# A change to a kernel

A Trainium2 kernel in raw Bass. Each change is traced through the code before it is run; then its result is given, and at the end why.

## The kernel

This version passes the check below. Parts that the changes do not touch are left out, as marked.

~~~python
from contextlib import ExitStack
import concourse.bass as bass
from concourse import mybir
F32 = mybir.dt.float32
F16 = mybir.dt.float16
BF16 = mybir.dt.bfloat16
I32 = mybir.dt.int32
ALU = mybir.AluOpType
ACT = mybir.ActivationFunctionType
AX_X = mybir.AxisListType.X
AX_XY = mybir.AxisListType.XY
ENGINE = mybir.EngineType
P = 128
WIN = 20
FRONT = 12
SHIFT = 5
BACK = WIN - SHIFT
GROUP = 8
# ... lines 19 to 25 stand in the diff
CHUNK = 512
LN_EPS = 1e-5
BN_EPS = 1e-5
def gnn_resnorm_kernel(nc, x, src, dst, edge_attr, etype, norm, weight, w_comp, bias0,
                       eps, w1, b1, gamma, beta, w2, b2, out):
    N, F = x.shape
    E = src.shape[0]
    B = weight.shape[0]
    R = w_comp.shape[0]
    H = w1.shape[1]
    assert F == P and H == 2 * P and R == 32
    T = -(-E // P)
    U = T // UNIT
    GU = GROUP // UNIT
    COUPLES = U // 2
    FRESH = E - (T - 1) * P
    TQ = T // 4
    assert T == 4 * TQ and T % (GROUP * RING) == 0 and 0 < FRESH <= P
    GROUPS = T // GROUP
# ... lines 45 to 47 left out
    assert WIDES * WIDE <= NP and 4 * WIDE <= 512
    CHUNKS = N // CHUNK
    REST = N - CHUNKS * CHUNK
    CT = CHUNK // P
    assert CHUNKS % 2 == 0 and 0 < REST <= P
# ... lines 53 to 56 left out
    assert TQ == 8 * STEPS and 0 < MOST < TQ - 1 and EVEN < N and 32 * B <= 512
    HIGHS = -(-N // P)
    KEYS = HIGHS * WIN
    FAR = 4096.0
    PAIRS = GROUPS // PAIR
    BLOCKS = PAIRS // BLOCK
    PITCH = HIGHS * BACK + 1
    assert SHIFT <= FRONT <= BACK and PITCH % 2 == 0
    assert PAIR * GROUP * P <= 2048 and KEYS <= 512 and FAR > KEYS and BLOCKS % 2 == 1
    PU = PAIR * GU
    RU = RING * GU
    assert T == U * UNIT and 4 % UNIT == 0
    assert GROUPS == PAIR * PAIRS and PAIRS == BLOCK * BLOCKS and RING == PAIR * BLOCK and BLOCK * SPREAD <= 512
    assert U % 2 == 0 and GU == 4 and 2 * (B + 1) * WIN <= 512
    LOOPED = CHUNKS - 1
    FULLS = CHUNKS * CT
    SIDES = 6
    def done_unit(k):
        return -(-(k + 1) * CHUNK * E // (N * UNIT * P)) + 2
# ... lines 76 to 92 stand in the diff
    RUN_AT = {run[0]: n for n, run in enumerate(RUNS)}
    REACHED.append(LOOPED)
    LAST_RUNS = [(b, REACHED[b] * CT, HIGHS) for b in range(BLOCKS)]
    def run_bank(n):
# ... lines 97 to 109 stand in the diff
    with ExitStack() as ctx:
        def sb(name, shape, dt=F32):
            return ctx.enter_context(nc.sbuf_tensor(name, shape, dt))
        def sem(name):
            return ctx.enter_context(nc.semaphore(name))
        attrs = sb("attrs", [P, 2 * GROUP, F])
        weighted_flat = sb("weighted", [P, 2 * GROUP * B * WIN])
        WIDTHS, STARTS, KEY_WIDTHS = (WIN, BACK), (0, SHIFT), (FRONT, BACK)
        HALF = GROUP // 2
        def weighted_tiles(s, i):
            lo = s * HALF * B * sum(WIDTHS) + i * HALF * B * WIDTHS[0]
            return weighted_flat[:, lo:lo + HALF * B * WIDTHS[i]].rearrange("p (t b n) -> p t b n", b=B, n=WIDTHS[i])
        rows_a = attrs[0:TQ, :, :].rearrange("p (i q) f -> p i q f", q=4)
        rows_b = weighted_flat[0:TQ, :].rearrange("p (i q f) -> p i q f", q=4, f=F)
# ... lines 124 to 131 left out
        src_i = sb("src_i", [P, T], I32)
        rel_t = sb("rel_t", [P, T])
        norm_t = sb("norm_t", [P, T])
        key_t = sb("key_t", [P, T])
        base_row = sb("base_row", [1, GROUPS, 2, GU], I32)
# ... lines 137 to 139 left out
        coef = sb("coef", [P, T, B])
        coef_flat = coef[:, :, :].rearrange("p t b -> p (t b)")
        adj_flat = sb("adj_flat", [P, 2 * HIGHS * SPREAD], F16)
        assert 2 * HIGHS * SPREAD >= 20 * P + 2 * T + 32 * TQ
        adj_ring = adj_flat[:, 0:2 * HIGHS * SPREAD].rearrange("p (s n) -> p s n", s=2)
        assert B * WIDE <= B * F
        dst_t = adj_flat[:, 20 * P:20 * P + 2 * T].bitcast(F32)
        quad_hot = adj_flat[:, 0:16 * P].bitcast(BF16).rearrange("p (s e) -> p s e", s=4)
        quad_rows = adj_flat[0:TQ, 20 * P + 2 * T:20 * P + 2 * T + 32 * TQ]
        etype16_rows = adj_flat[0:TQ, 16 * P:20 * P].rearrange("p (q e) -> p q e", q=4)
        etype_rows = coef_flat[0:TQ, 0:4 * P].bitcast(I32).rearrange("p (q e) -> p q e", q=4)
        high_row, unit_row, step_row = (coef_flat[0:1, (8 + 2 * i) * P:(8 + 2 * i) * P + U] for i in range(3))
        assert U <= 2 * P
        etype_hot_flat = sb("etype_hot", [P, 26 * P])
        assert 26 * P >= N and 52 * P >= KEYRING * UNIT * PITCH
# ... lines 155 to 159 left out
        ident16 = sb("ident16", [P, P], F16)
        iota_key = sb("iota_key", [P, PITCH], F16)
        iota_win = sb("iota_win", [P, WIN])
        iota_wide = sb("iota_wide", [P, WIDE])
        wide_starts = sb("wide_starts", [P, WIDES])
        iota_col = sb("iota_col", [P, 1])
# ... lines 166 to 174 stand in the diff
        beta_col = sb("beta_col", [P, 2])
        b2_col = sb("b2_col", [P, 1])
        eps_col = sb("eps_col", [P, 1])
        one_eps = sb("one_eps", [P, 1])
        sums_flat = sb("sums_flat", [P, (B + 1) * NP + SPREAD])
        sums = sums_flat[:, 0:(B + 1) * NP].rearrange("p (b n) -> p b n", n=NP)
        key_hot = etype_hot_flat[:, 0:KEYRING * UNIT * PITCH // 2].bitcast(F16).rearrange("p (s t n) -> p s t n", t=UNIT, n=PITCH)
# ... lines 182 to 195 stand in the diff
            lo = s * HALF * sum(WIDTHS) + i * HALF * WIDTHS[0]
            return hot_flat[:, lo:lo + HALF * WIDTHS[i]].rearrange("p (t n) -> p t n", n=WIDTHS[i])
        wide_hot_sb = weighted_flat[:, B * F + 2 * H:B * F + 2 * H + WIDE]
        wide_weighted = weighted_flat[:, 0:B * WIDE] \
            .rearrange("p (b n) -> p b n", n=WIDE)
        node_stage = attrs[:, 0:2 * CT, :].rearrange("p (s t) f -> p s t f", s=2)
        layer_stage = attrs[:, 2 * CT:4 * CT, :].rearrange("p (s t) f -> p s (t f)", s=2)
        out_stage = gathered_flat[:, 0:HIGHS * F].rearrange("p (t f) -> p t f", f=F)
# ... lines 204 to 209 stand in the diff
                return sums[:, 2, CHUNK // 2 + c * F // 2:CHUNK // 2 + (c + 1) * F // 2].bitcast(BF16)
            return sums[:, 1 + c // 2, k * CHUNK + c % 2 * (CHUNK // 2):k * CHUNK + (c % 2 + 1) * (CHUNK // 2)].bitcast(BF16)
        def sums_rows(r, first, tiles):
            return sums[:, 3 + 2 * r:5 + 2 * r, first:first + tiles * SPREAD // 2].bitcast(F16)
        def flat_rows(flat, first, tiles):
            return flat[:, first:first + BLOCK * tiles * SPREAD // 2].bitcast(F16).rearrange("p (g n) -> p g n", g=BLOCK)
        RUN_WIDTH, LAST_WIDTH = 2 * CT * SPREAD // 2, (HIGHS - (LOOPED - 1) * CT) * SPREAD // 2
# ... lines 217 to 234 stand in the diff
        relu_stage = sums[:, 2:4, 0:2 * CHUNK].rearrange("p s (j n) -> p s j n", j=2)
        bn_part = sb("bn_part", [P, 2, CHUNKS + 1, 6])
        bn_mv = sb("bn_mv", [P, 2, 2])
# ... lines 238 to 242 left out
        ln_part = sb("ln_part", [P, 2, CT, 6])
        ln_mv = sb("ln_mv", [P, 2, CT, 2])
        ln_std = sb("ln_std", [P, 2, CT])
        ln_rstd = sb("ln_rstd", [P, 2, CT])
        ln_shift = sb("ln_shift", [P, 2, CT])
        psum = ctx.enter_context(nc.psum_tensor("psum", [P, 8, 512], F32))
# ... lines 249 to 256 left out
        def pair_counts(p):
            return adj_ring[:, p % 2, :].rearrange("p (h n) -> p h n", n=SPREAD)
# ... lines 259 to 264 left out
        weights_in = sem("weights_in")
# ... lines 266 to 287 left out
        gather_in = [sem(f"gather_in{i}") for i in range(RU)]
        attrs_in = [sem(f"attrs_in{i}") for i in range(2)]
        hot_ready = sem("hot_ready")
        select_ready = sem("select_ready")
        counts_mm = sem("counts_mm")
        sums_mm = sem("sums_mm")
        added = sem("added")
# ... lines 295 to 300 left out
        parts_ready = sem("parts_ready")
        side_ready = sem("side_ready")
        bases_mm = sem("bases_mm")
# ... lines 304 to 309 left out
        st_var = sem("st_var")
        st_std = sem("st_std")
        st_rstd = sem("st_rstd")
# ... lines 313 to 319 stand in the diff
        nbr_added = sem("nbr_added")
        round_done = [sem(f"round_done{r}") for r in range(2)]
        wide_slot = [sem(f"wide_slot{r}") for r in range(2)]
# ... lines 323 to 365 left out
        def chunk_pipeline(engine, *stages, order=None):
            def step(k, s):
                for lag in order or range(len(stages)):
                    stage = stages[lag]
                    if stage is None or isinstance(k, int) and not 0 <= k - lag <= CHUNKS:
                        continue
                    rest = isinstance(k, int) and k - lag == CHUNKS
# ... lines 373 to 375 left out
            for k in range(whole):
                step(k, k % 2)
            with engine.Fori(whole // 2, CHUNKS // 2) as i:
                for s in range(2):
                    step(i * 2 + s, s)
            for k in range(CHUNKS, CHUNKS + len(stages)):
                step(k, k % 2)
        def chunk_bank(k):
            return 5 if k == CHUNKS else 6
# ... lines 385 to 388 left out
        attr_tiles = edge_attr[0:(T - 1) * P, :].rearrange("(t p) f -> p t f", p=P)
        last_edges = slice(E - P, E)
        @block.sync
        def _(sp):
            for s in range(2):
                sp.sem_inc(x1_out[s], 16)
            def load_rows(rows, ap, signal, spare=None):
# ... lines 396 to 398 left out
                sp.dma_start(rows[TQ - 1:TQ, 0:3, :],
                             ap[(T - 4) * P:(T - 1) * P].rearrange("(t q e) -> t q e", q=3, e=P)).then_inc(signal, 16)
# ... lines 401 to 419 left out
            with sp.If(wide < 1):
                def load_attrs(g):
                    if g >= 2:
                        sp.wait_ge(sums_mm, (g - 1) * GU // 2)
                    lo = g % 2 * GROUP
                    own = GROUP - 1 if g + 1 == GROUPS else GROUP
                    sp.dma_start(attrs[:, lo:lo + own, :],
                                 attr_tiles[:, g * GROUP:g * GROUP + own, :]).then_inc(attrs_in[g % 2], 16)
                    if own < GROUP:
                        sp.dma_start(attrs[:, lo + own, :], edge_attr[last_edges, :]).then_inc(attrs_in[g % 2], 16)
                def store_adjacency(p):
                    sp.wait_ge(counts_added, (p + 1) * (PU - 1))
# ... lines 432 to 438 stand in the diff
                    else:
                        sp.dma_start(target[0:REST, :], rows_of(x, k, REST)).then_inc(rest_back, 16)
                def counts_of(b, first, last):
                    return adjacency[:, b * BLOCK:(b + 1) * BLOCK, first * SPREAD:last * SPREAD]
                def stored(b):
# ... lines 444 to 457 stand in the diff
                    if n >= LASTS:
                        sp.wait_ge(nbr_mm, NRUNS + 1 + n - LASTS + 1)
                    sp.dma_start(last_buffer(n), counts_of(b, first, last)).then_inc(last_in[n % LASTS], 16)
                load_attrs(0)
                load_attrs(1)
# ... lines 463 to 488 stand in the diff
                def load_attr(t, rows):
                    wait_alone(sp, wide_tile[0], t + 1)
                    sp.dma_start(attrs[:, 0, :], rows).then_inc(wide_attr, 16)
                with sp.Fori(0, T - 1) as t:
                    load_attr(t, edge_attr[bass.ds(t * P, P), :])
                load_attr(T - 1, edge_attr[last_edges, :])
# ... lines 495 to 500 left out
                def store_x1(i, k, s, n):
                    wait_alone(sp, x1_ready, (k + 2) * CT + len(tiles_of(n)))
# ... lines 503 to 505 left out
                with sp.Fori(0, CHUNKS // 2 - 1) as i:
# ... lines 507 to 509 left out
                load_x(CHUNKS, 0, REST)
                for s in range(2):
                    store_x1(CHUNKS // 2 - 1, CHUNKS - 2 + s, s, CHUNK)
                store_x1(CHUNKS // 2, CHUNKS, 0, REST)
                sp.wait_ge(x1_out[0], 16 * (CHUNKS // 2 + 2))
                sp.wait_ge(x1_out[1], 16 * (CHUNKS // 2 + 1))
            def store_out(k, s, n):
                wait_alone(sp, out_ready, (k + 2) * CT + len(tiles_of(n)))
                sp.dma_start(rows_of(out, k, n), out_stage[:, bass.ds(k * CT, CT), :] if n == CHUNK
                             else out_stage[0:n, k * CT, :]).then_inc(out_done, 16)
            chunk_pipeline(sp, store_out)
            sp.wait_ge(out_done, 16 * (CHUNKS + 1))
        @block.gpsimd
        def _(pool):
# ... lines 524 to 538 left out
            nc.gpsimd.iota(iota_key[:, :], [[1, PITCH]], base=0, channel_multiplier=0, **IMPRECISE).then_inc(const_ready, 1)
            nc.gpsimd.memset(zero_col[:, :], 0.0).then_inc(const_ready, 1)
            nc.gpsimd.memset(ln_eps_col[:, :], LN_EPS).then_inc(const_ready, 1)
            def gather_unit(u):
                if u >= RU:
                    pool.wait_ge(sums_mm, (u - RU) // 2 + 1)
                for t in range(u * UNIT, (u + 1) * UNIT):
                    pool.indirect_dma_start(
                        gathered[:, t % (RING * GROUP), :], None, x[:, :],
                        bass.IndirectOffsetOnAxis(src_i[:, t:t + 1], 0)).then_inc(gather_in[u % RU], 16)
            pool.wait_ge(src_i_ready, 1)
            for u in range(RU):
                gather_unit(u)
            wide = read_flag(pool, ENGINE.Pool)
            with pool.If(wide < 1):
                for u in range(RU, U):
                    gather_unit(u)
            with pool.Else():
                for s in range(RU):
                    pool.wait_ge(gather_in[s], 16 * UNIT)
                for r, table in enumerate((x, x1_table)):
                    if r == 1:
                        pool.wait_ge(x1_out[0], 16 * (CHUNKS // 2 + 2))
                        pool.wait_ge(x1_out[1], 16 * (CHUNKS // 2 + 1))
                    with pool.Fori(0, T) as t:
# ... lines 564 to 568 left out
        def _(act):
            act.sem_inc(agg_relu, 2)
            act.sem_inc(out_ready, 2 * CT)
# ... lines 572 to 577 left out
            nc.scalar.activation(sums_flat[:, :], zero_col[:, 0:1].to_broadcast([P, (B + 1) * NP + SPREAD]),
                                 ACT.Copy).then_inc(zeroed, 1)
            act.dma_start(bias0_col[:, :], bias0.rearrange("(p a) -> p a", a=1)).then_inc(weights_in, 16)
            act.dma_start(b2_col[:, :], b2.rearrange("(p a) -> p a", a=1)).then_inc(weights_in, 16)
            for col, vec in ((b1_col, b1), (gamma_col, gamma), (beta_col, beta)):
                for j in range(2):
                    act.dma_start(col[:, j:j + 1],
# ... lines 585 to 594 stand in the diff
                                             zero_col[:, 0:1].to_broadcast([P, size]), ACT.Copy)
                if j == GROUP - 1:
                    piece.then_inc(adj_zeroed, 1)
            def copy_counts(u):
                p, j = u // PU, u % PU
                if u % GU == 0:
                    offsets = nc.values_load_multi_w_load_instructions(
                        base_row[0:1, u // GU, 1, :], engines=(ENGINE.Activation,), min_val=0, max_val=SPREAD - WIN,
                        skip_runtime_bounds_check_because="the flag says so")[1]
                    places[:] = offsets
# ... lines 605 to 607 left out
                else:
                    act.wait_ge(counts_copied, u)
                    if u > SIDES:
                        act.wait_ge(counts_added, (u - SIDES) - (u - SIDES) // PU)
                act.wait_ge(counts_mm, u + 1)
                if j == 0:
                    nc.scalar.activation(target[:, :, 0:WIN], counts, ACT.Copy).then_inc(counts_copied, 1)
                else:
                    nc.scalar.activation(side[:, u % SIDES, :].unsqueeze(2), counts[:, :, 0:1],
                                         ACT.Copy).then_inc(side_ready, 1)
                    nc.scalar.activation(target[:, :, bass.ds(places[u % GU] + 1, WIN - 1)], counts[:, :, 1:WIN],
                                         ACT.Copy).then_inc(counts_copied, 1)
            def keep_agg(k, n):
                act.wait_ge(bases_mm, k + 1)
                nc.scalar.activation(chunk_row(0, k)[:, 0:n], psum[:, chunk_bank(k), 0:n], ACT.Relu,
                                     bias=bias0_col[:, 0:1]).then_inc(agg_kept, 1)
            def chunk_deviations(k, n):
                c, rows = len(tiles_of(n)), min(n, P)
                act.wait_ge(st_var, k * CT + c)
                nc.scalar.activation(ln_std[0:rows, k % 2, 0:c], ln_mv[0:rows, k % 2, 0:c, 1], ACT.Sqrt,
                                     bias=ln_eps_col[0:rows, 0:1]).then_inc(st_std, 1)
            def keep_x1_columns(k, n):
                act.wait_ge(x1_back, k + 1)
                nc.scalar.activation(x1_t[:, k * CHUNK:k * CHUNK + n], psum[:, chunk_bank(k), 0:n],
                                     ACT.Copy).then_inc(x1_kept, 1)
            places = [None] * GU
            with act.If(wide < 1):
                act.wait_ge(coef_ready, STEPS)
                for j in range(GROUP):
                    zero_adjacency(0, j)
                for u in range(U):
# ... lines 639 to 645 left out
                    for k in range(LOOPED):
                        if u == FIRST[k] + 4:
                            keep_agg(k, CHUNK)
                        if u == FIRST[k] + 9:
# ... lines 650 to 658 stand in the diff
                for k, n in late_chunks:
                    chunk_deviations(k, n)
                for k, n in late_chunks:
                    keep_x1_columns(k, n)
            def wide_slots(r):
                for s in range(RU):
                    act.wait_ge(gather_in[s], 16 * UNIT)
                with act.Fori(0, T) as t:
# ... lines 667 to 673 left out
            def deviations(r):
                def stage(k, s, n):
                    c, rows = len(tiles_of(n)), min(n, P)
                    act.wait_ge(ln_var[r], k * CT + c)
                    nc.scalar.activation(ln_std[0:rows, s, 0:c], ln_mv[0:rows, s, 0:c, 1], ACT.Sqrt,
                                         bias=ln_eps_col[0:rows, 0:1]).then_inc(ln_std_ready[r], 1)
                return stage
            def keep_x1(k, s, n):
                act.wait_ge(x1_turned, k + 3)
                nc.scalar.activation(x1_t[:, span(k, n)], psum[:, 4 + s, 0:n], ACT.Copy).then_inc(x1_t_ready, 1)
# ... lines 684 to 690 stand in the diff
            act.wait_ge(weights_in, 16 * 12)
            def keep_hidden(k, s, n):
                act.wait_ge(hidden_mm, k + 1)
# ... lines 694 to 705 left out
            def normalise_out(k, s, n):
                act.wait_ge(shift_ready, k + 1)
                for i, rows in tiles_of(n):
                    nc.scalar.activation(out_stage[0:rows, bass.ds(k * CT + i, 1), :].rearrange("p t f -> p (t f)"),
# ... lines 710 to 714 left out
        def _(pe):
# ... lines 716 to 719 left out
            def turn(rows, bank):
                turned_rows = psum[:, bank, 0:T].rearrange("p (t q) -> p q t", q=4)
# ... lines 722 to 738 left out
            for place, col in ((0, base_col), (U, high_col)):
                unit_rows = psum[0:1, 4, place:place + U].rearrange("p (t h) -> p h t", h=2)
# ... lines 741 to 749 left out
            nc.tensor.matmul(psum[0:1, 4, 2 * U:2 * U + 8], ones_col[:, :], beyond[:, :],
                             start=True, stop=True).then_inc(turned, 1)
            def coefficient_products(k):
# ... lines 753 to 759 left out
                tiles = psum[:, 7 - c % 2 * 7, k % 2 * 16 * B:(k % 2 + 1) * 16 * B].rearrange("p (j q b) -> p q j b", q=4, b=B)
# ... lines 761 to 773 left out
            def narrow_sums():
                pe.wait_ge(coef_ready, STEPS)
                def sums_of_unit(u):
                    g, s, w = u // GU, u // GU % 2, u // 2
                    pe.wait_ge(gather_in[u % RU], (u // RU + 1) * 16 * UNIT)
                    if u % GU == 0:
                        pe.wait_ge(attrs_in[s], (g // 2 + (2 if g + 1 == GROUPS else 1)) * 16)
                        pe.wait_ge(select_ready, g + 1)
                    if u % 2 == 0 and w >= 3:
                        pe.wait_ge(added, 2 * (w - 2))
                    ps = unit_psum(u)
                    for i in range(UNIT):
                        nc.tensor.matmul(ps[:, 0:B, STARTS[i]:STARTS[i] + WIDTHS[i]],
                                         gathered[:, (u * UNIT + i) % (RING * GROUP), 0:F],
                                         weighted_tiles(s, i)[:, u % GU, :, :],
                                         start=(i == 0), stop=(i == UNIT - 1))
                    for i in range(UNIT):
                        j = (u * UNIT + i) % GROUP
                        last = nc.tensor.matmul(ps[:, B, STARTS[i]:STARTS[i] + WIDTHS[i]], attrs[:, s * GROUP + j, :],
                                                hot_tiles(s, i)[:, u % GU, :],
                                                start=(i == 0), stop=(i == UNIT - 1))
                    if u % 2:
                        last.then_inc(sums_mm, 1)
                def counts_of_unit(u):
# ... lines 798 to 800 left out
                    for i in range(UNIT):
                        source = key_hot[:, u % KEYRING, i, 0:HIGHS * KEY_WIDTHS[i]].rearrange("p (h n) -> p h n", h=HIGHS)
                        for lo, hi in ((0, FRONT), (FRONT, WIN)):
                            if STARTS[i] < hi and lo < STARTS[i] + KEY_WIDTHS[i]:
                                lo = max(lo, STARTS[i])
                                last = nc.tensor.matmul(adj_counts(u)[:, :, lo:hi], low_hot[:, u % KEYRING, i, :],
                                                        source[:, :, lo - STARTS[i]:hi - STARTS[i]],
                                                        start=(i == 0), stop=(i == UNIT - 1 and hi == WIN))
                    last.then_inc(counts_mm, 1)
                def bases(k, n, first, last):
                    bank = psum[:, chunk_bank(k), 0:n]
                    for b in range(first, last):
                        product = nc.tensor.matmul(bank, w_base[:, b, :], sums[:, b, k * CHUNK:k * CHUNK + n],
                                                   start=(b == 0), stop=(b == B - 1))
                    if last == B:
                        product.then_inc(bases_mm, 1)
# ... lines 817 to 822 left out
                def turn_norm(k, n):
                    pe.wait_ge(st_norm, k * CT + len(tiles_of(n)))
# ... lines 825 to 827 left out
                    last.then_inc(x1_back, 1)
                def block_products(bank, buffer, first, last):
                    counts = buffer.rearrange("p g (h n) -> p g h n", n=SPREAD)
                    for h in range(first, last):
                        k, i = h // CT, h % CT
                        rows = REST if k == CHUNKS else P
                        for c in range(3):
                            product = nc.tensor.matmul(psum[:, bank, 0:BLOCK * SPREAD],
                                                       x1_part(k, c)[0:rows, i * F:(i + 1) * F],
                                                       counts[0:rows, :, h - first, :], start=(h == first and c == 0),
# ... lines 838 to 845 stand in the diff
                        pe.wait_ge(nbr_added, BLOCK * (before[-1] + 1))
# ... lines 847 to 853 stand in the diff
                    for k in range(LOOPED):
                        step = u - FIRST[k]
                        if step == 0:
                            pe.wait_ge(added, done_unit(k))
                            own_bank = [m for m in range(runs_before(u // 2)) if run_bank(m) == 6]
                            if own_bank:
                                pe.wait_ge(nbr_added, BLOCK * (own_bank[-1] + 1))
                        if 0 <= step < 4:
                            bases(k, CHUNK, 2 * step, 2 * step + 2)
                        if step == 5:
                            turn_back(k, CHUNK)
                        if step == 13:
                            turn_norm(k, CHUNK)
# ... lines 867 to 878 stand in the diff
                turn_norm(CHUNKS, REST)
                pe.wait_ge(parts_ready, CHUNKS + 1)
                for n, (b, first, last) in enumerate(LAST_RUNS):
                    pe.wait_ge(last_in[n % LASTS], 16 * (n // LASTS + 1))
                    if n >= 4:
                        pe.wait_ge(nbr_added, BLOCK * (NRUNS + 1 + n - 3))
                    block_products(n % 4, last_buffer(n), first, last)
            def wide_round(r):
                with pe.Fori(0, T) as t:
# ... lines 888 to 890 left out
                    with pe.Fori(0, WIDES) as w:
                        if r == 0:
                            pe.wait_ge(wide_select, t * WIDES + w + 1)
                            for h in range(B // 4):
                                nc.tensor.matmul(psum[:, h, 0:4 * WIDE], gathered[:, 0, 0:F],
# ... lines 896 to 898 left out
                        else:
                            pe.wait_ge(wide_hot[r], t * WIDES + w + 1)
                            last = nc.tensor.matmul(wide_psum(B), gathered[:, 0, 0:F], wide_hot_sb[:, :],
# ... lines 902 to 908 left out
            def through_bases(k, s, n):
                pe.wait_ge(agg_relu, k + 1)
                for b in range(B):
                    last = nc.tensor.matmul(psum[:, s, 0:n], w_base[:, b, :], sums[:, b, span(k, n)],
# ... lines 913 to 918 left out
            def turn_x1(k, s, n):
                pe.wait_ge(x1_ready, (k + 2) * CT + len(tiles_of(n)))
# ... lines 921 to 927 left out
            with pe.Else():
                wide_round(0)
                pe.wait_ge(round_done[0], 1)
                pe.wait_ge(weights_in, 16 * 12)
                chunk_pipeline(pe, through_bases, turn_agg, turn_x1)
                wide_round(1)
            pe.wait_ge(weights_in, 16 * 12)
# ... lines 935 to 950 left out
            def turn_out(k, s, n):
                pe.wait_ge(out_t_ready, k + 3)
                pe.wait_ge(out_ready, k * CT + CT)
# ... lines 954 to 956 left out
        def _(dve):
            steps = [0]
            def link(instruction):
                steps[0] += 1
                instruction.then_inc(prep, 1)
                dve.wait_ge(prep, steps[0])
# ... lines 963 to 966 left out
            dve.sem_inc(x1_ready, 2 * CT)
# ... lines 968 to 974 left out
            nc.vector.tensor_copy(src_i[:, :], psum[:, 0, 0:T]).then_inc(src_i_ready, 1)
# ... lines 976 to 1031 left out
            def weight_hot(g, s):
# ... lines 1033 to 1038 left out
                last.then_inc(select_ready, 1)
# ... lines 1040 to 1043 left out
            nc.vector.tensor_copy(norm_t[:, :], psum[:, 0, 0:T]).then_inc(norm_ready, 1)
# ... lines 1045 to 1104 left out
            def keys_hot(u):
                if u >= KEYRING:
                    dve.wait_ge(counts_mm, u - KEYRING + 1)
# ... lines 1108 to 1115 left out
            def chunk_residual(k, n):
# ... lines 1117 to 1128 left out
                dve.wait_ge(st_stats, k * CT + c)
# ... lines 1130 to 1141 left out
            def chunk_split(k, n, half):
# ... lines 1143 to 1145 left out
                if half == 0:
                    dve.wait_ge(st_norm, k * CT + c)
# ... lines 1148 to 1150 left out
                else:
# ... lines 1152 to 1154 left out
                    nc.vector.tensor_tensor(part[2], rest, part[1], ALU.subtract).then_inc(parts_ready, 1)
            def chunk_own(k, n):
                dve.wait_ge(x1_kept, k + 1)
# ... lines 1158 to 1160 left out
            def block_bases(b):
                return nc.values_load_multi_w_load_instructions(
                    base_row[0:1, :, 0, :].rearrange("p (g h) j -> p g h j", h=PAIR)[:, b * BLOCK:(b + 1) * BLOCK, 0, 0],
                    engines=(ENGINE.DVE,), min_val=0,
                    max_val=N - 1, skip_runtime_bounds_check_because="bases are node numbers")[1]
            def add_block(n, bank, firsts):
                dve.wait_ge(nbr_mm, n + 1)
                for j in range(BLOCK):
                    window = sums_flat[:, bass.ds(firsts[j] + B * NP, SPREAD)]
                    if BLOCK * n + j:
                        dve.wait_ge(nbr_added, BLOCK * n + j)
                    nc.vector.tensor_tensor(window, psum[:, bank, j * SPREAD:(j + 1) * SPREAD], window,
                                            ALU.add).then_inc(nbr_added, 1)
            def narrow_sums():
                for u in range(KEYRING - 1):
                    keys_hot(u)
                def shared_column(u, share):
# ... lines 1178 to 1183 left out
                    nc.vector.tensor_tensor(shared, side[:, u % SIDES, :].unsqueeze(2), shared, ALU.add).then_inc(counts_added, 1)
                waiting = []
                for w in range(COUPLES):
                    g = 2 * w // GU
                    if w % 2 == 0:
                        places = nc.values_load_multi_w_load_instructions(
                            base_row[0:1, g, :, :].rearrange("p h j -> p (h j)"), engines=(ENGINE.DVE,), min_val=0,
# ... lines 1191 to 1196 stand in the diff
                    for k in range(LOOPED):
                        if w == FIRST[k] // 2 + 9:
                            dve.wait_ge(own_added, k + 1)
                    for j in range(2):
                        u = 2 * w + j
                        window = sums[:, :, bass.ds(places[u % GU], WIN)]
# ... lines 1203 to 1216 stand in the diff
                    waiting = [(2 * w + j, shares[(2 * w + j) % GU]) for j in range(2)]
                    for k in range(LOOPED):
                        if w == FIRST[k] // 2 + 3:
                            chunk_residual(k, CHUNK)
                        if w == FIRST[k] // 2 + 5:
                            chunk_norm(k, CHUNK)
                            chunk_split(k, CHUNK, 0)
                        if w == FIRST[k] // 2 + 6:
                            chunk_split(k, CHUNK, 1)
                        if w == FIRST[k] // 2 + 8:
                            dve.wait_ge(added, 2 * w + 2)
                            dve.wait_ge(nbr_added, BLOCK * runs_before(w))
                            chunk_own(k, CHUNK)
                    if w % 2 == 1 and g + 2 < GROUPS:
# ... lines 1231 to 1235 left out
                dve.wait_ge(added, U)
                if COUPLES - 1 in RUN_AT:
                    add_block(RUN_AT[COUPLES - 1], run_bank(RUN_AT[COUPLES - 1]), block_bases(RUNS[-1][1]))
                late_chunks = ((CHUNKS - 1, CHUNK), (CHUNKS, REST))
# ... lines 1240 to 1245 left out
                add_block(NRUNS, 7, block_bases(BLOCKS - 1))
                dve.wait_ge(nbr_added, BLOCK * (NRUNS + 1))
                for k, n in late_chunks:
                    chunk_own(k, n)
                dve.wait_ge(own_added, CHUNKS + 1)
                for n, (b, first, last) in enumerate(LAST_RUNS):
                    add_block(NRUNS + 1 + n, n % 4, block_bases(b))
                dve.wait_ge(nbr_added, BLOCK * (NRUNS + 1 + BLOCKS))
            def wide_round(r):
                adds = 2 if r == 0 else 1
                with dve.Fori(0, T) as t:
# ... lines 1257 to 1276 left out
                dve.wait_ge(wide_add[r], T * WIDES * adds + 1)
                dve.sem_inc(round_done[r], 1)
            def statistics(r, k, s, n, source):
                for i, rows in tiles_of(n):
                    nc.vector.bn_stats(ln_part[0:rows, s, i, :], source(i, rows)).then_inc(ln_stats[r], 1)
                wait_alone(dve, ln_stats[r], k * CT + len(tiles_of(n)))
# ... lines 1283 to 1292 left out
            def first_residual(k, s, n):
# ... lines 1294 to 1298 left out
                nc.vector.tensor_tensor(node_stage[0:rows, s, 0:c, :],
                                        psum[0:rows, 2 + s, 0:c * P].rearrange("p (t f) -> p t f", f=F),
# ... lines 1301 to 1305 left out
                normalise(0, k, s, n, tile, tile, x1_ready)
            def add_own(k, s, n):
                dve.wait_ge(x1_t_ready, k + 3)
# ... lines 1309 to 1315 stand in the diff
                dve.sem_inc(round_done[1], 1)
            with dve.Else():
                wide_round(0)
                chunk_pipeline(dve, first_residual, first_norm, order=(1, 0))
                chunk_pipeline(dve, add_own)
                dve.wait_ge(own_added, CHUNKS + 1)
# ... lines 1322 to 1328 left out
            dve.wait_ge(bn_step, 2 * (CHUNKS + 1))
# ... lines 1330 to 1346 left out
            def second_shift(k, s, n):
                c, top = len(tiles_of(n)), min(n, P)
                dve.wait_ge(ln_std_ready[1], k + 1)
                dve.wait_ge(out_ready, k * CT + CT)
# ... lines 1351 to 1358 left out
def kernel(**inputs):
# ... lines 1360 to 1365 left out
    for name in _INS:
# ... lines 1367 to 1370 left out
        args.append(nc.dram_tensor(f"in_{name}_dram", a.shape, _mybir.dt.from_np(a.dtype), kind="ExternalInput").ap())
    args.append(nc.dram_tensor("out_0_dram", inputs['x'].shape, _mybir.dt.float32, kind="ExternalOutput").ap())
# ... lines 1373 to 1375 left out
~~~

## The check

Each version is built for the chip and then run in the instruction-level simulator with its race detector on. The run must end, and the outputs must be finite and agree with the reference within bounds. A version can fail by a data race, a semaphore race, a deadlock, NaN or inf, wrong values, a read of memory that it has not written, or a refusal by the build. The simulator fills memory that was never written with NaN and refuses most reads of bytes that still belong to an earlier tile.

## Change 1, to the kernel above

~~~diff
--- before.py
+++ after.py
@@ -19,7 +19,7 @@
 UNIT = 2
 RING = 4
 PAIR = 2
-KEYRING = 4
+KEYRING = 6
 SLOTS = 4
 SPREAD = 144
 BLOCK = 2
@@ -76,17 +76,38 @@
     FIRST = [-(-(done_unit(k) + 4) // 2) * 2 for k in range(LOOPED)]
     STRIDE = done_unit(1) - done_unit(0)
     assert FIRST[-1] + 20 < U and all(done_unit(k) == done_unit(0) + k * STRIDE for k in range(LOOPED))
+    NEARS, FARS, COEFS = 2, 2, 5
+    RUN_TILES = CT * SPREAD
+    FREE_COEF = -(-RUN_TILES // (GROUP * B))
+    LEAD = 3
+    def split_step(k):
+        return (FIRST[k] // 2 + 8) // 2
+    def block_step(b):
+        return BLOCK * PAIR * b + (5 if b < BLOCKS - 2 else 4)
+    def places_for(chunks):
+        places = [(i, split_step(chunks - 1)) for i in range(NEARS)]
+        places += [(NEARS + i, split_step(2)) for i in range(FARS)]
+        if chunks == 1:
+            places = [(NEARS + FARS + i, (i + 1) * FREE_COEF - 2) for i in range(COEFS)] + places
+        return places
     def plan_runs():
-        runs, reached = [], [0] * (BLOCKS - 1)
+        runs, reached, used = [], [0] * (BLOCKS - 1), {}
         for w in range(COUPLES):
             held = any(first - 2 <= 2 * w + 1 <= first + 15 for first in FIRST)
             ready = sum(2 * w >= first + 16 for first in FIRST)
-            best = max((min(2, ready - reached[b]) if w >= 8 * b + 12 else 0, -b) for b in range(BLOCKS - 1))
-            if best[0] <= 0 or held and w % 2:
+            best = max((min(2, ready - reached[b]) if w >= 2 * block_step(b) + (5 if b < BLOCKS - 2 else 6) else 0, -b) for b in range(BLOCKS - 1))
+            if held and w % 2:
                 continue
-            b = -best[1]
-            runs.append((w, b, reached[b], reached[b] + best[0]))
-            reached[b] += best[0]
+            for chunks in range(best[0], 0, -1):
+                b = -best[1]
+                steps = [(max(opens, -(-used.get(place, 0) // 2), block_step(b)), i, place)
+                         for i, (place, opens) in enumerate(places_for(chunks))]
+                step, _, place = min(steps)
+                if 2 * step + 2 + LEAD <= w:
+                    runs.append((w, b, reached[b], reached[b] + chunks, place, step))
+                    reached[b] += chunks
+                    used[place] = w
+                    break
         return runs, reached
     RUNS, REACHED = plan_runs()
     NRUNS = len(RUNS)
@@ -97,13 +118,8 @@
         return 6 + (RUNS[n][0] + 1) % 2
     def runs_before(w):
         return sum(run[0] < w for run in RUNS)
-    def run_ring(n):
-        return 4 if 2 * RUNS[n][0] >= FIRST[2] + 16 else 2
-    RUN_BUF = []
-    for n in range(NRUNS):
-        RUN_BUF.append((RUN_BUF[-1] + 1) % run_ring(n) if n else 0)
     def run_uses(n):
-        return [m for m in range(n) if RUN_BUF[m] == RUN_BUF[n]]
+        return [m for m in range(n) if RUNS[m][4] == RUNS[n][4]]
     assert HIGHS * SPREAD % GROUP == 0
     adjacency = nc.dram_tensor("adjacency", (P, PAIRS, HIGHS * SPREAD), F16, kind="Internal").ap()
     x1_table = nc.dram_tensor("x1_table", (N, F), F32, kind="Internal").ap()
@@ -166,9 +182,6 @@
         own_col = sb("own_col", [P, 1])
         zero_col = sb("zero_col", [P, 1])
         ln_eps_col = sb("ln_eps_col", [P, 1])
-        assert 2 * H <= (T - RING * GROUP) * B
-        w1_sb = coef_flat[:, 0:H]
-        w2_sb = coef_flat[:, H:2 * H].rearrange("p (j o) -> p j o", j=2)
         bias0_col = sb("bias0_col", [P, 1])
         b1_col = sb("b1_col", [P, 2])
         gamma_col = sb("gamma_col", [P, 2])
@@ -182,14 +195,20 @@
         x1_t = sums[:, B - 1, 0:N]
         gathered_flat = sb("gathered_flat", [P, RING * GROUP * (F + P // 2)])
         gathered = gathered_flat[:, 0:RING * GROUP * F].rearrange("p (t f) -> p t f", f=F)
-        low_hot = gathered_flat[:, RING * GROUP * F:RING * GROUP * F + KEYRING * UNIT * P // 2].bitcast(F16) \
+        LOW_AT = KEYRING * UNIT * PITCH // 2
+        assert LOW_AT + KEYRING * UNIT * P // 2 <= 26 * P
+        low_hot = etype_hot_flat[:, LOW_AT:LOW_AT + KEYRING * UNIT * P // 2].bitcast(F16) \
             .rearrange("p (s t n) -> p s t n", t=UNIT, n=P)
-        LOW = RING * GROUP * F + KEYRING * UNIT * P // 2
+        LOW = RING * GROUP * F
+        W_AT = LOW + T
+        SIDE_AT = W_AT + B * F
+        OUT_AT = SIDE_AT + SIDES * HIGHS // 2 + 1
+        assert OUT_AT + 2 * H <= RING * GROUP * (F + P // 2)
         low_t = gathered_flat[:, LOW:LOW + T]
-        w_base = gathered_flat[:, LOW + T:LOW + T + B * F].rearrange("p (b o) -> p b o", b=B)
-        side = gathered_flat[:, LOW + T + B * F:LOW + T + B * F + SIDES * HIGHS // 2].bitcast(F16) \
-            .rearrange("p (s h) -> p s h", h=HIGHS)
-        assert LOW + T + B * F + SIDES * HIGHS // 2 <= RING * GROUP * (F + P // 2)
+        w_base = gathered_flat[:, W_AT:W_AT + B * F].rearrange("p (b o) -> p b o", b=B)
+        side = gathered_flat[:, SIDE_AT:SIDE_AT + SIDES * HIGHS // 2].bitcast(F16).rearrange("p (s h) -> p s h", h=HIGHS)
+        w1_sb = gathered_flat[:, OUT_AT:OUT_AT + H]
+        w2_sb = gathered_flat[:, OUT_AT + H:OUT_AT + 2 * H].rearrange("p (j o) -> p j o", j=2)
         src_slots = sb("src_slots", [P, RING * GROUP], I32)
         hot_flat = sb("hot", [P, 2 * GROUP * WIN])
         def hot_tiles(s, i):
@@ -204,6 +223,8 @@
         x_stage = gathered_flat[:, HIGHS * F:HIGHS * F + 2 * CHUNK].rearrange("p (s t f) -> p s t f", s=2, f=F)
         attrs_flat = attrs[:, :, :].rearrange("p t f -> p (t f)")
         def chunk_row(r, k):
+            if k == CHUNKS - 1 and r == 1:
+                return attrs_flat[:, CHUNK:2 * CHUNK]
             return sums[:, 3 + r, k * CHUNK:(k + 1) * CHUNK] if k < CHUNKS else attrs_flat[:, r * P:(r + 1) * P]
         def x1_part(k, c):
             if k == CHUNKS:
@@ -217,18 +238,23 @@
         assert RUN_WIDTH <= 2 * CHUNK and 2 * RUN_WIDTH <= 3 * CHUNK
         assert all(HIGHS - first <= HIGHS - (LOOPED - 1) * CT for _, first, _ in LAST_RUNS)
         assert 2 * RUN_WIDTH + 2 * LAST_WIDTH <= LOOPED * CHUNK
+        assert 4 * LAST_WIDTH <= T * B and COEFS * RUN_TILES <= T * B
         assert 6 * LAST_WIDTH <= RING * GROUP * F and 2 * LAST_WIDTH <= 2 * GROUP * B * WIN
         assert BLOCK * LOOPED * CT * SPREAD // 2 <= 26 * P
         def run_buffer(n):
-            place = RUN_BUF[n]
-            return sums_rows(place % 2, place // 2 * RUN_WIDTH, (RUNS[n][3] - RUNS[n][2]) * CT)
-        LASTS = 8
+            place, tiles = RUNS[n][4], (RUNS[n][3] - RUNS[n][2]) * CT
+            if place >= NEARS + FARS:
+                return flat_rows(coef_flat, (place - NEARS - FARS) * RUN_TILES, tiles)
+            return sums_rows(place % 2, place // 2 * RUN_WIDTH, tiles)
+        LASTS = 10
         def last_buffer(n):
             tiles, place = LAST_RUNS[n][2] - LAST_RUNS[n][1], n % LASTS
             if place < 4:
                 return sums_rows(place % 2, 2 * RUN_WIDTH + place // 2 * LAST_WIDTH, tiles)
-            if place < 7:
-                return flat_rows(gathered_flat, (place - 4) * 2 * LAST_WIDTH, tiles)
+            if place < 6:
+                return flat_rows(coef_flat, (place - 4) * 2 * LAST_WIDTH, tiles)
+            if place < 9:
+                return flat_rows(gathered_flat, (place - 6) * 2 * LAST_WIDTH, tiles)
             return flat_rows(weighted_flat, 0, tiles)
         row_buffer = flat_rows(etype_hot_flat, 0, LOOPED * CT)
         hidden = sums[:, 0:2, 0:N]
@@ -313,7 +339,7 @@
         st_norm = sem("st_norm")
         x1_back = sem("x1_back")
         x1_kept = sem("x1_kept")
-        run_in = [sem(f"run_in{i}") for i in range(4)]
+        run_in = [sem(f"run_in{i}") for i in range(NEARS + FARS + COEFS)]
         last_in = [sem(f"last_in{i}") for i in range(LASTS)]
         row_in = sem("row_in")
         nbr_mm = sem("nbr_mm")
@@ -432,7 +458,10 @@
                     sp.dma_start(adjacency[:, p:p + 1, :].rearrange("p g n -> p (g n)"),
                                  adj_ring[:, p % 2, :]).then_inc(adj_out[p % 2], 16)
                 def load_rows_of_x(k):
-                    sp.wait_ge(bases_mm, k + 1)
+                    if k < LOOPED:
+                        sp.wait_ge(bases_mm, k + 1)
+                    else:
+                        sp.wait_ge(sums_mm, COUPLES - GU // 2)
                     target = chunk_row(1, k)
                     if k < CHUNKS:
                         sp.dma_start(target.rearrange("p (t f) -> p t f", f=F), rows_of(x, k, CHUNK)).then_inc(rows_back, 16)
@@ -444,14 +473,17 @@
                     for i in range(2):
                         sp.wait_ge(adj_out[i], 16 * (b + 1))
                 def load_run(n):
-                    w, b, first, last = RUNS[n]
+                    w, b, first, last, place, step = RUNS[n]
                     stored(b)
-                    chunks = 3 if run_ring(n) == 4 else last
-                    sp.wait_ge(x1_back, chunks)
-                    sp.wait_ge(parts_ready, chunks)
+                    if place >= NEARS + FARS:
+                        sp.wait_ge(select_ready, (place - NEARS - FARS + 1) * FREE_COEF)
+                    else:
+                        chunks = 3 if place >= NEARS else last - first
+                        sp.wait_ge(x1_back, chunks)
+                        sp.wait_ge(parts_ready, chunks)
                     if run_uses(n):
                         sp.wait_ge(nbr_mm, run_uses(n)[-1] + 1)
-                    sp.dma_start(run_buffer(n), counts_of(b, first * CT, last * CT)).then_inc(run_in[RUN_BUF[n]], 16)
+                    sp.dma_start(run_buffer(n), counts_of(b, first * CT, last * CT)).then_inc(run_in[place], 16)
                 def load_last(n):
                     b, first, last = LAST_RUNS[n]
                     stored(b)
@@ -463,26 +495,27 @@
                 for g in range(GROUPS):
                     if g + 2 < GROUPS:
                         load_attrs(g + 2)
-                    if g % PAIR == PAIR - 1:
-                        store_adjacency(g // PAIR)
+                    for n in range(NRUNS):
+                        if RUNS[n][5] == g:
+                            load_run(n)
                     for k in range(LOOPED):
                         if g == (FIRST[k] + 3) // GU:
                             load_rows_of_x(k)
-                    for w in (2 * g + 3, 2 * g + 4):
-                        if w in RUN_AT:
-                            load_run(RUN_AT[w])
+                    if g % PAIR == PAIR - 1:
+                        store_adjacency(g // PAIR)
                 sp.wait_ge(x1_back, LOOPED)
                 sp.wait_ge(parts_ready, LOOPED)
+                load_rows_of_x(CHUNKS - 1)
+                load_rows_of_x(CHUNKS)
                 for n in range(4):
                     load_last(n)
+                sp.wait_ge(counts_mm, U)
+                stored(BLOCKS - 1)
+                sp.dma_start(row_buffer, counts_of(BLOCKS - 1, 0, LOOPED * CT)).then_inc(row_in, 16)
                 sp.wait_ge(sums_mm, COUPLES)
+                sp.wait_ge(nbr_mm, NRUNS)
                 for n in range(4, LASTS):
                     load_last(n)
-                load_rows_of_x(CHUNKS - 1)
-                load_rows_of_x(CHUNKS)
-                stored(BLOCKS - 1)
-                sp.wait_ge(counts_mm, U)
-                sp.dma_start(row_buffer, counts_of(BLOCKS - 1, 0, LOOPED * CT)).then_inc(row_in, 16)
                 for n in range(LASTS, BLOCKS):
                     load_last(n)
             with sp.Else():
@@ -585,10 +618,9 @@
                                   vec[j * P:(j + 1) * P].rearrange("(p a) -> p a", a=1)).then_inc(weights_in, 16)
             act.dma_start(eps_col[:, :], eps.partition_broadcast(P)).then_inc(weights_in, 16)
             act.dma_start(w_base, weight.rearrange("b i o -> i b o")).then_inc(weights_in, 16)
+            act.dma_start(w1_sb, w1[:, :]).then_inc(weights_in, 16)
+            act.dma_start(w2_sb, w2.rearrange("(j p) o -> p j o", p=P)).then_inc(weights_in, 16)
             wide = read_flag(act, ENGINE.Activation)
-            def load_weights():
-                act.dma_start(w1_sb, w1[:, :]).then_inc(weights_in, 16)
-                act.dma_start(w2_sb, w2.rearrange("(j p) o -> p j o", p=P)).then_inc(weights_in, 16)
             def zero_adjacency(s, j):
                 size = HIGHS * SPREAD // GROUP
                 piece = nc.scalar.activation(adj_ring[:, s, j * size:(j + 1) * size],
@@ -650,9 +682,6 @@
                             chunk_deviations(k, CHUNK)
                         if u == FIRST[k] + 14:
                             keep_x1_columns(k, CHUNK)
-                    if u == U - RU:
-                        act.wait_ge(select_ready, GROUPS - RING)
-                        load_weights()
                 late_chunks = ((CHUNKS - 1, CHUNK), (CHUNKS, REST))
                 for k, n in late_chunks:
                     keep_agg(k, n)
@@ -684,7 +713,6 @@
             with act.If(wide > 0):
                 wide_slots(0)
                 act.wait_ge(round_done[0], 1)
-                load_weights()
                 act.wait_ge(weights_in, 16 * 12)
                 chunk_pipeline(act, relu_agg, deviations(0), keep_x1)
                 wide_slots(1)
@@ -838,8 +866,8 @@
                                                        stop=(h == last - 1 and c == 2))
                     product.then_inc(nbr_mm, 1)
                 def run_products(n):
-                    w, b, first, last = RUNS[n]
-                    pe.wait_ge(run_in[RUN_BUF[n]], 16 * (len(run_uses(n)) + 1))
+                    w, b, first, last, place, step = RUNS[n]
+                    pe.wait_ge(run_in[place], 16 * (len(run_uses(n)) + 1))
                     pe.wait_ge(parts_ready, last)
                     before = [m for m in range(n) if run_bank(m) == run_bank(n)]
                     if before:
@@ -847,7 +875,7 @@
                     if run_bank(n) == 6:
                         pe.wait_ge(x1_kept, last)
                     block_products(run_bank(n), run_buffer(n), first * CT, last * CT)
-                pe.wait_ge(weights_in, 16 * 10)
+                pe.wait_ge(weights_in, 16 * 12)
                 for u in range(U):
                     sums_of_unit(u)
                     counts_of_unit(u)
@@ -867,12 +895,15 @@
                     if u % 2 and u // 2 in RUN_AT:
                         run_products(RUN_AT[u // 2])
                 pe.wait_ge(added, U)
-                pe.wait_ge(nbr_added, BLOCK * NRUNS)
+                own_bank = [m for m in range(NRUNS) if run_bank(m) == 6]
+                if own_bank:
+                    pe.wait_ge(nbr_added, BLOCK * (own_bank[-1] + 1))
                 bases(CHUNKS - 1, CHUNK, 0, B)
                 pe.wait_ge(counts_copied, U)
                 bases(CHUNKS, REST, 0, B)
                 turn_back(CHUNKS - 1, CHUNK)
                 turn_back(CHUNKS, REST)
+                pe.wait_ge(nbr_added, BLOCK * NRUNS)
                 pe.wait_ge(row_in, 16)
                 block_products(7, row_buffer, 0, LOOPED * CT)
                 turn_norm(CHUNKS - 1, CHUNK)
@@ -1191,6 +1222,8 @@
                             max_val=N - 1, skip_runtime_bounds_check_because="bases are node numbers")[1]
                         shares = [nc.s_assert_within(place, 0, SPREAD - WIN, skip_runtime_bounds_check_because=
                                                      "the flag says so") for place in places[GU:2 * GU]]
+                    if w - 1 in RUN_AT:
+                        firsts = block_bases(RUNS[RUN_AT[w - 1]][1])
                     dve.wait_ge(sums_mm, w + 1)
                     if runs_before(w - 1) > runs_before(w - 2):
                         dve.wait_ge(nbr_added, BLOCK * runs_before(w - 1))
@@ -1203,14 +1236,13 @@
                         if u:
                             dve.wait_ge(added, u)
                         nc.vector.tensor_tensor(window, unit_psum(u), window, ALU.add).then_inc(added, 1)
-                    if w - 1 in RUN_AT:
-                        n = RUN_AT[w - 1]
-                        firsts = block_bases(RUNS[n][1])
-                        dve.wait_ge(added, 2 * w + 2)
-                        add_block(n, run_bank(n), firsts)
                     for u in (2 * w + KEYRING - 1, 2 * w + KEYRING):
                         if u < U:
                             keys_hot(u)
+                    if w - 1 in RUN_AT:
+                        n = RUN_AT[w - 1]
+                        dve.wait_ge(added, 2 * w + 2)
+                        add_block(n, run_bank(n), firsts)
                     for u, share in waiting:
                         if u % PU:
                             shared_column(u, share)
@@ -1309,7 +1341,7 @@
                 total = sums[:, B, span(k, n)]
                 nc.vector.scalar_tensor_tensor(total, x1_t[:, span(k, n)], one_eps[:, 0:1], total,
                                                ALU.mult, ALU.add).then_inc(own_added, 1)
-            dve.wait_ge(weights_in, 16 * 10)
+            dve.wait_ge(weights_in, 16 * 12)
             link(nc.vector.tensor_scalar(one_eps[:, :], eps_col[:, :], 1.0, None, ALU.add))
             with dve.If(wide < 1):
                 narrow_sums()
~~~

### Trace

1. Inventory, in diff order.
- KEYRING goes 4→6, so key_hot and low_hot have six slots.
- plan_runs gives each run a place and an SP step, with new places in coef_flat. run_ring and RUN_BUF go.
- w1_sb and w2_sb move from coef_flat to gathered_flat. low_hot moves from gathered_flat to etype_hot_flat. low_t, w_base and side shift.
- `chunk_row(1, CHUNKS-1)` moves to attrs_flat[512:1024].
- LASTS goes 8→10, with two last buffers in coef_flat. run_in goes 4→9 semaphores.
- SP gets a new order and new waits. ACT issues the w1/w2 DMAs early. PE and DVE wait for 16*12 on weights_in.
- PE's tail waits only for bank 6 before the late bases.
- DVE loads firsts early and issues add_block after keys_hot.

2. Sizes.
- bases runs 2*step..2*step+2 for four steps, so B=8.
- KEYS<=512 gives HIGHS<=25. An even CHUNKS with the old fit of 2*RUN_WIDTH+2*LAST_WIDTH in LOOPED*CHUNK gives CHUNKS=6, HIGHS=25, LOOPED=5.
- RUN_WIDTH=576 and LAST_WIDTH=9*72=648.
- T=32*BLOCKS with BLOCKS odd. The new assert 5*576=2880<=8T needs T>=360; OUT_AT+512=5708+T<=6144 needs T<=436. T=416 fits both, but T=352 would fail the first. E is not printed. The constants fit T=416 closely (the old gathered_flat use is 6123 of 6144), so T=416 is taken: U=208, COUPLES=104, BLOCKS=13, GROUPS=52.

3. Space.
- PITCH=376 and LOW_AT=6*376=2256; low_hot ends at 2256+768=3024<=3328.
- gathered_flat: low_t 4096..4512, w_base ..5536, side 75 floats, OUT_AT=5612, end 6124<=6144.
- Coef last buffers need 4*648=2592<=3328.
- No new SBUF tensor is added, and seven semaphores are a small growth.

4. row_buffer covers 2880 floats of etype_hot_flat, part of low_hot included. Its DMA follows `sp.wait_ge(counts_mm, U)`, and both rings are read only by the count matmuls that precede it. The first keys (five units now) reach further into etype_hot_flat. PE has finished its coefficient products before those coefs exist. How DVE learns this stands in left-out lines, and the old ring already wrote the start of the tensor.

5. The key ring. Couple w writes u=2w+5 and 2w+6, and `dve.wait_ge(counts_mm, u - KEYRING + 1)` asks for 2w and 2w+1. The old ring asked 2w+3-3=2w and 2w+1: identical. PE has issued unit 2w before sums_mm reaches w+1, so nothing circles.

6. Runs in coef. Place i covers floats 576i..576i+575, which is 9 groups of 64. SP waits select_ready>=9(i+1), so those groups' weight_hot has completed. A one-chunk run fills BLOCK*4*72=576 exactly, and these places are offered only for chunks==1. The last buffers over the same floats come after `sp.wait_ge(sums_mm, COUPLES)` and `sp.wait_ge(nbr_mm, NRUNS)`.

7. Runs in sums. Near places cover columns 0..575 of rows 3–4 or 5–6: one chunk uses 0..287, two use 0..575, and the waits ask x1_back and parts_ready for 1 or 2 chunks. Far places cover 576..1151 and wait for 3. Reuse waits nbr_mm of the previous use, and each place has its own run_in, so no two DMAs share a semaphore in flight.

8. Does the plan meet the LAST_RUNS assert (each block at least 4 chunks)? With E/N near 17, FIRST is about 40,74,108,142,176 and ready rises at w=28,45,62,79,96. By hand: w=28 takes b0 in coef 0 (step 7); w=33 b1 (step 14); w=34 b2 near 0; w=40 b3. Later, w=79 and 80 give b8 two chunks each, w=81–86 bring b0–b5 to 4, w=88 and 90 do b9, w=92 and 94 finish b6 and b7, w=96 and 97 do b10, and w=102 and 103 do b11 (step 48, 2*48+5=101<=102). All reach 4.

9. Can SP's new order deadlock? At step g it waits sums_mm 2(g+1), with attrs for couples up to 2g+5 available. stored(b) at step 4b+5 needs stores issued at 4b+1 and 4b+3. Splits finish at couple FIRST/2+6, inside 2g+5 for g=split_step. Reuse at step>=ceil(w/2) needs couple w<=2g. Conversely PE at couple w needs step<=(w-5)/2; the store at step-1 needs DVE only to couple 2*step<=w-5. b=11 steps at 48, after the store at 47. No cycle appears.

10. add_block later on DVE. PE's same-bank run at w+2 needs the add in couple w+1, whose keys_hot asks unit 2w+2; PE has issued it. At step==0, a bank 6 run at couple FIRST/2-1 would circle, but `held and w % 2` excludes it. The next couple waits `nbr_added, BLOCK * runs_before(w - 1)` before touching sums, and chunk_own still follows the add. firsts is loaded for the same condition that uses it.

11. chunk_row in attrs. Floats 512..1023 are tiles 4..7 of slot 0. Group 51 is in slot 1; group 50 ends at sums_mm=102, which is `COUPLES - GU // 2`. REST rows in 128..255 of slot 0 have the same guard. rows_back keeps its order of k.

12. PE tail. bases(5) writes bank 6 after the last bank 6 add; chunk CHUNKS uses bank 5 after counts_copied U. Bank 7 gets the row product only after `nbr_added, BLOCK * NRUNS`. turn_back's bank is left out, but in the loop it already runs alongside bank 7 runs. Row b<B reads are apart from add_block's row B.

13. Weights. Twelve DMAs now arrive early and the printed waits ask the full 192. Any left-out wait at 160 is not visible. The early targets start at float 5612, away from gather floats 0..4095.

14. LASTS. Places 6..8 reach 3888<4096, after sums_mm COUPLES. n=10 waits nbr_mm NRUNS+2, that is last run 0 done. SP needs nothing from PE's last products before places 4..9 load.

15. The wide path: x_stage covers 3200..4223 and now overlaps low_t from 4096. Whether wide rounds read low_t is left out, and the narrow run never uses x_stage.

16. Weighing. No printed line yields a fault. The riskiest new access is the run DMA into coef_flat, closed by `sp.wait_ge(select_ready, (place - NEARS - FARS + 1) * FREE_COEF)`. Residual risk lies in T and in left-out lines. A pass is forecast.

Verdict before the run: it passes the check (chance of passing: 80 in 100).

### Result

The version failed with a data race.

~~~text
PsumBankConflict: PSUM bank conflict (core 0): PE WRITE(psum) and the earlier Activation READ(psum) both use PSUM bank 6, partitions 0-31, and nothing orders them: the earlier instruction is Activation instruction #482 and engine PE is only synchronized with Activation instructions through #479.
Prior Instruction I-4363 : ACT Activation wait:S[x1_back]>=4 out=[dt.float32@sums_flat_set+23544:[[28440, 128], [1, 512]]] in=[dt.float32@psum_set+3072:[[4096, 128], [1, 512]], 0, 1, 0] func=ActivationFunctionType.Copy  update:S[x1_kept]++1
Current Instruction I-7973 :  PE Matmult wait:S[x1_kept]>=2 out=[dt.float32@psum_set+3072:[[4096, 128], [1, 288]]] in=[dt.float16@sums_flat_set+18864:[[56880, 128], [6288, 2], [1, 144]], dt.bfloat16@sums_flat_set+6288:[[56880, 128], [1, 128]]] start_tensor_calc=True stop_tensor_calc=False tile_size=(128, 128) tile_position=(0, 0) 
~~~

## Trying a fix

PE's Matmult writes bank 6 after `x1_kept`>=2, while the earlier ACT copy, which waits for `x1_back`>=4, may still be reading bank 6: it is `keep_x1_columns(3, CHUNK)`. `run_products` waits `pe.wait_ge(x1_kept, last)`. That counts the chunks the run multiplies, not those already turned through its bank. The new `w >= 2 * block_step(b) + ...` test in `plan_runs` sets it off. With the trace's sizes, block 8 first qualifies at couple 79, an odd couple and so bank 6, just after chunk 3, yet takes chunks 0 and 1. The repair must count every chunk that used bank 6 before couple w: those with `2 * w >= first + 16`, since odd held couples run nothing. Waiting at this write keeps the plan. Later `bases` already follow `chunk_own` through `added`, so need no mending.

~~~diff
--- before.py
+++ after.py
@@ -874,5 +874,5 @@
                         pe.wait_ge(nbr_added, BLOCK * (before[-1] + 1))
                     if run_bank(n) == 6:
-                        pe.wait_ge(x1_kept, last)
+                        pe.wait_ge(x1_kept, sum(2 * w >= start + 16 for start in FIRST))
                     block_products(run_bank(n), run_buffer(n), first * CT, last * CT)
                 pe.wait_ge(weights_in, 16 * 12)
~~~

The wait now covers ACT's last read of bank 6 before each run there; for the failing run it asks 4 instead of 2. It is never below `last`, because a block reaches at most `ready` chunks. PE issues `turn_norm` at step 13 and the run at step 17 or later, and ACT's copy stands at step 14, so no circle appears. The risk left is a second fault hidden behind this one, in the moved buffers or the reordered tail, where left-out lines matter. Chance of passing: 76 in 100.

The patched version passed the check.

The run confirms that the wait for every chunk turned through bank 6 closes the race, and that no second fault lay behind it under the check; the patched version was not run on a chip. The patch keeps the whole plan and gives up only a run's freedom to start before that copy ends. The printed code shows no other place to mend.

## Why change 1 failed

A TensorE write into a PSUM bank must be ordered after the earlier reads of that bank and quadrant by other engines, whatever its own operands need. Before the change, by the trace's estimate of FIRST, couple 79 took block 0 from 3 chunks to 4, so `last` happened to cover the copy. The Trainium skill's PSUM page calls a TensorE write beside a ScalarE read of one bank and quadrant a collision with wrong reads; x1 columns could also be overwritten unread.

The trace in hindsight. Step 10 went wrong. It checked bank 6 only for adds and for a circular wait ("a bank 6 run at couple FIRST/2-1 would circle"), and no step visited `pe.wait_ge(x1_kept, last)`, which the diff left unchanged and shows only as a context line. The trace silently assumed that a wait for the run's operands also frees the bank from ACT's latest read.

Step 8 already held the counterexample: "w=79 and 80 give b8 two chunks each". `keep_x1_columns` for chunk 3 stands at u=FIRST+14=156, three units before the run at u=159. Comparing `last` with the number of chunks already turned would have shown the gap, but step 8 tested the plan only for the LAST_RUNS assert.

Step 16's "No printed line yields a fault" is false, and its riskiest access, the coef_flat runs, is not what the message reports. The patched version passed with those runs, the moved buffers and the reordered tail in place. E, and with it FIRST, remains an estimate.

To carry over. When a change reorders work on a shared PSUM bank, check that each write is ordered, by its own wait or through others, after the latest earlier reader of the same bank and quadrant on each other engine. A wait count taken from the operands covers that reader by itself only where it is at least the reader's count, and a new order can break that.
